# A change to a kernel

A Trainium2 kernel in Tile. Each change is traced through the code before it is run; then its result is given, and at the end why.

## The inputs

From the reference program:

~~~python
kernel_name = 'mk_xattn_seq_d2_seqx_r4_93c8c7'
~~~

The reference program's inputs, by name, type and shape:

~~~text
x: float32 [4, 512, 320]
ctx_768: float32 [4, 1601, 192]
L0_xattn_n1_g: float32 [320]
L0_xattn_n1_b: float32 [320]
L0_xattn_q1: float32 [320, 320]
L0_xattn_k1: float32 [320, 320]
L0_xattn_v1: float32 [320, 320]
L0_xattn_o1_w: float32 [320, 320]
L0_xattn_o1_b: float32 [320]
L0_xattn_n2_g: float32 [320]
L0_xattn_n2_b: float32 [320]
L0_xattn_q2: float32 [320, 320]
L0_xattn_k2: float32 [192, 320]
L0_xattn_v2: float32 [192, 320]
L0_xattn_o2_w: float32 [320, 320]
L0_xattn_o2_b: float32 [320]
L0_xattn_n3_g: float32 [320]
L0_xattn_n3_b: float32 [320]
L0_xattn_ff_w1: float32 [320, 2560]
L0_xattn_ff_b1: float32 [2560]
L0_xattn_ff_w2: float32 [1280, 320]
L0_xattn_ff_b2: float32 [320]
L1_xattn_n1_g: float32 [320]
L1_xattn_n1_b: float32 [320]
L1_xattn_q1: float32 [320, 320]
L1_xattn_k1: float32 [320, 320]
L1_xattn_v1: float32 [320, 320]
L1_xattn_o1_w: float32 [320, 320]
L1_xattn_o1_b: float32 [320]
L1_xattn_n2_g: float32 [320]
L1_xattn_n2_b: float32 [320]
L1_xattn_q2: float32 [320, 320]
L1_xattn_k2: float32 [192, 320]
L1_xattn_v2: float32 [192, 320]
L1_xattn_o2_w: float32 [320, 320]
L1_xattn_o2_b: float32 [320]
L1_xattn_n3_g: float32 [320]
L1_xattn_n3_b: float32 [320]
L1_xattn_ff_w1: float32 [320, 2560]
L1_xattn_ff_b1: float32 [2560]
L1_xattn_ff_w2: float32 [1280, 320]
L1_xattn_ff_b2: float32 [320]
~~~

## The kernel

This version passes the check below. Parts that the changes do not touch are left out, as marked.

~~~python
from collections import deque
from contextlib import ExitStack
import concourse.bass as bass
import concourse.tile as tile
from concourse import mybir
from concourse.masks import make_identity
from concourse._compat import with_exitstack
F32 = mybir.dt.float32
F32R = mybir.dt.float32r
I32 = mybir.dt.int32
AF = mybir.ActivationFunctionType
ALU = mybir.AluOpType
AX = mybir.AxisListType
PSUM = bass.MemoryType.PSUM
B, N, D = 4, 512, 320
S2, CTX = 1601, 192
H, DH = 20, 16
FF = 4 * D
L = 2
EPS = 1e-5
P = 128
NQ = N // P
G, HG = 5, 4
GD = HG * DH
SLOT = 32
GT = GD // SLOT
VW = DH + 1
NC2 = (S2 + P - 1) // P
DK = [(0, 0, 112), (1, 112, 112), (2, 224, 96)]
CK = [(0, 0, 96), (1, 96, 96)]
KB = CTX // 32
QT = (NC2 - 1) * 32
TAIL = S2 - 4 * QT
PIECE = (QT + 32) // 4
NHC = FF // P
AHEAD = 8
PARTS = [(0, 2 * HG), (2 * HG, H)]
FK = [(0, 0, P), (1, P, P)]
REST = D - 2 * P
NAMES = (
# ... lines 41 to 43 left out
    def __init__(self):
        self.at = {"PE": 0.0, "ACT": 0.0, "DVE": 0.0}
        self.free = [i * 1e-6 for i in range(8)]
        self.ready = [0.0] * 8
        self.bank_of = {}
        self.tiles = {}
        self.mode = None
        self.opens = {}
    def first(self):
        i = min(range(8), key=lambda i: self.free[i])
        assert self.free[i] < 1e8, self.bank_of
        return i
    def give(self, i, t):
        self.bank_of = {n: k for n, k in self.bank_of.items() if k != i}
        self.bank_of[t.tensor.name] = i
        self.opens[i] = self.free[i]
        self.free[i] = 1e9
    def unread(self, t):
        b = self.bank_of[t.tensor.name]
        self.free[b] = self.ready[b]
    def see(self, r):
        i = r.ins
        kind = type(i).__name__
        banks = {self.bank_of.get(x.bass_ap.tensor.name) for x in list(i.ins) + list(i.outs) if hasattr(x, "bass_ap")}
        banks.discard(None)
        sizes = []
        for x in list(i.outs) + list(i.ins):
            if hasattr(x, "bass_ap"):
                n = 1
                for _, k in list(x.ap)[1:]:
                    n *= k
                sizes.append(n)
        if kind == "InstMatmult":
            (b,) = banks
            mode = tuple(i.tile_size or (P, P))
            if mode != self.mode:
                self.at["PE"] = max([self.at["PE"], *self.tiles.values()]) + 0.25
                self.tiles, self.mode = {}, mode
            pos = tuple(i.tile_position or (0, 0))
            self.at["PE"] = max(self.at["PE"], self.opens.get(b, 0.0) + 0.1)
            one = i.ins[0].dtype == F32R
            cost = max(sizes[0] * (1 if one else 4) / 2280, 0.06)
            self.tiles[pos] = max(self.tiles.get(pos, 0.0), self.at["PE"]) + cost
            self.ready[b] = self.tiles[pos]
            return r
        eng = "ACT" if "Activat" in str(i.engine) else "DVE"
        n = max(sizes)
        cost, more, late = (0.112 + n / 1400, 0.14, 0.1) if eng == "ACT" else (0.042 + n / 960, 0.12, 0.17)
        start = max([self.at[eng]] + [self.ready[b] + late for b in banks])
        self.at[eng] = start + cost
        for b in banks:
            self.free[b] = start + cost + more
        return r
def slices(n, k):
    out, at = [], 0
    for i in range(k):
        w = n // k + (i < n % k)
        out.append((at, w))
        at += w
    return out
@with_exitstack
def kernel_body(ctx: ExitStack, tc: tile.TileContext, x, context, ws, out):
    nc = tc.nc
    dma = nc.sync.dma_start
    const = ctx.enter_context(tc.tile_pool(name="const", bufs=1))
    wpool = ctx.enter_context(tc.tile_pool(name="weights", bufs=1))
    one = ctx.enter_context(tc.tile_pool(name="one", bufs=1))
    two = ctx.enter_context(tc.tile_pool(name="two", bufs=2))
    three = ctx.enter_context(tc.tile_pool(name="three", bufs=3))
    dram = ctx.enter_context(tc.tile_pool(name="dram", bufs=1, space=bass.MemoryType.DRAM))
    ps = ctx.enter_context(tc.tile_pool(name="ps", bufs=1, space=PSUM))
    pace_of = Pace()
    see = pace_of.see
    def bank(name, shape=(P, 512)):
        i = pace_of.first()
        t = ps.tile(list(shape), F32, tag=f"bank{i}", name=name)
        pace_of.give(i, t)
        return t
    ctx.enter_context(tc.manual_schedule())
    ident = const.tile([P, P], F32, name="ident")
    make_identity(nc, ident)
    columns_of = const.tile([P, NC2 * H * VW + SLOT - VW], F32, name="vals")
    nc.gpsimd.memset(columns_of, 1.0)
    vals = columns_of[:, : NC2 * H * VW].rearrange("p (c h w) -> p c h w", h=H, w=VW)
    nmax = [const.tile([P, HG * NQ], F32, name=f"nmax{i}") for i in range(2)]
    kbuf = [const.tile([P, 4 * QT + P], F32, name=f"kT{i}") for i in range(4)]
    qbuf = [const.tile([P, 2, 2, N // 2], F32, name=f"q{i}") for i in range(4)]
    mrows = [const.tile([P, N], F32, name=f"m{i}") for i in range(2)]
    for m in mrows:
        nc.gpsimd.memset(m, 0.0)
    units_of = const.tile([P, P], F32, name="units")
    nc.gpsimd.memset(units_of, 1.0)
    fill = qbuf[3][:, 0].rearrange("p e n -> p (e n)")
    see(nc.vector.memset(fill, 1.0))
    xs = [const.tile([P, NQ, D], F32, name=f"x{b}") for b in range(B)]
    loaded = {}
    def load_x(b):
        src = x[b].rearrange("(c p) d -> p c d", p=P)
        def part(t):
            dma(out=xs[b][:, t], in_=src[:, t])
            loaded[b] = clock["round"] if t == NQ - 1 else 1 << 30
        return [lambda t=t: part(t) for t in range(NQ)]
    wself = wpool.tile([P, 9 * D], F32, name="wself")
    wq1, wk1, wv1 = (wself[:, i * 3 * D : (i + 1) * 3 * D].rearrange("p (k d) -> p k d", d=D) for i in range(3))
    wo = wpool.tile([P, 3, D], F32, name="wo")
    w1 = wpool.tile([P, 2, 2 * FF], F32, name="w1")
# ... lines 150 to 154 left out
    w1r = wpool.tile([P, FF], F32, name="w1r")
    w2 = wpool.tile([P, NHC, D], F32, name="w2")
# ... lines 157 to 164 left out
    own = const.tile([P, 7, N], F32, name="pr")
# ... lines 166 to 171 left out
    def place():
        these = places[at_place["kind"]]
        at_place["i"] = (at_place["i"] + 1) % len(these)
        return these[at_place["i"]]
    b1 = wpool.tile([P, 2 * NHC], F32, name="b1")
    brow = [wpool.tile([P, D], F32, name=f"brow{i}") for i in range(2)]
    lng = [wpool.tile([P, 3], F32, name=f"lng{i}") for i in range(3)]
    lnb = [wpool.tile([P, 3], F32, name=f"lnb{i}") for i in range(3)]
    loads = deque()
    def now(fs):
        for f in fs:
            f()
    def load_rows(t, w, chunks):
        return [lambda k=k, at=at, n=n: dma(out=t[:n, k, :], in_=w[at : at + n, :]) for k, at, n in chunks]
    def load_columns(t, v, chunks):
        with nc.allow_non_contiguous_dma(reason="a vector's elements go to partitions"):
            for k, at, n in chunks:
                dma(out=t[:n, k : k + 1], in_=v[at : at + n].rearrange("(p o) -> p o", o=1))
    def load_row(t, v):
        dma(out=t, in_=v.rearrange("(o d) -> o d", o=1).to_broadcast([P, D]))
    def load_bias(l, i):
        if i > 2:
            l, i = l + 1, i - 3
        if l < L:
            load_row(brow[(3 * l + i) % 2], ws[l][("o1_b", "o2_b", "ff_b2")[i]])
    def load_norm(l, i):
        for t, v in ((lng[i], ws[l][f"n{i + 1}_g"]), (lnb[i], ws[l][f"n{i + 1}_b"])):
            load_columns(t, v, FK if i == 2 else DK)
            if i == 2:
                for half in range(2):
                    load_columns(t[half * REST :], v, [(2, 2 * P, REST)])
    def load_self(l):
        return [lambda: load_norm(l, 0)] + [
            f for t, n in ((wq1, "q1"), (wk1, "k1"), (wv1, "v1")) for f in load_rows(t, ws[l][n], DK)
        ]
    def load_out(l, name):
        return load_rows(wo, ws[l][name], DK)
    def load_cross(l):
        def quarter(t, n, i):
            dma(out=t[i * 32 : (i + 1) * 32], in_=ws[l][n].rearrange("(k p) d -> p k d", p=32))
        return (
            [lambda: load_norm(l, 1)]
            + load_rows(wq2, ws[l]["q2"], DK)
            + load_rows(wv2, ws[l]["v2"], CK)
            + [lambda t=t, n=n, i=i: quarter(t, n, i) for t, n in ((wk_q, "k2"), (wv_q, "v2")) for i in range(4)]
        )
    def load_ff(l):
        def small():
            load_norm(l, 2)
            with nc.allow_non_contiguous_dma(reason="a vector's elements go to partitions"):
                dma(out=b1, in_=ws[l]["ff_b1"].rearrange("(c p) -> p c", p=P))
        return [small]
    def load_first(l):
        def last_rows(half):
            dma(
                out=w1r[half * REST : (half + 1) * REST, :],
                in_=ws[l]["ff_w1"][2 * P :, half * FF : (half + 1) * FF],
            )
        n = 2 * FF // 5
        second = ws[l]["ff_w2"].rearrange("(c p) f -> p c f", p=P)
        return (
            [
                lambda k=k, at=at, c=c: dma(out=w1[:, k, c : c + n], in_=ws[l]["ff_w1"][at : at + P, c : c + n])
                for k, at, _ in FK
                for c in range(0, 2 * FF, n)
            ]
            + [lambda half=half: last_rows(half) for half in range(2)]
            + [lambda c=c: dma(out=w2[:, c : c + 2], in_=second[:, c : c + 2]) for c in range(0, NHC, 2)]
        )
    class Unit:
        def __init__(self, l, kind, b, g):
            self.l, self.kind, self.b, self.g = l, kind, b, g
            self.cross = kind == "cross"
            self.nkeys = S2 if self.cross else N
            self.nch = (self.nkeys + P - 1) // P
            self.cols = [c * P for c in range(self.nch)]
            if self.cross:
                self.cols = [c % 4 * QT + c // 4 * P for c in range(self.nch - 1)] + [4 * QT]
            self.keyed = False
            self.slots = []
            self.kwhen = self.qwhen = None
            self.vmade = [0, 0]
            self.made = {"q": 0, "k": 0, "kv": 0}
            self.scored = 0
            self.valued = 0
            self.steps = 2 * self.nch if kind != "ff" else 2 * NHC + NQ
            self.before = self.other = None
            self.early = False
            self.own = {}
            self.pairs = self.hT = self.q = self.kvT = None
    units = []
    for l in range(L):
        for kind in ("self", "cross"):
            for b in range(B):
                for g in range(G):
                    units.append(Unit(l, kind, b, g))
        for b in range(B):
            units.append(Unit(l, "ff", b, 0))
    at = 0
    for i, u in enumerate(units):
        u.i = i
        u.start = at
        at += u.steps
    attn = [u for u in units if u.kind != "ff"]
    for i, u in enumerate(attn):
        u.n = i
        u.before = attn[i - 1] if i else None
        u.m = (i % (2 * B * G)) % (B * G)
        u.early = u.cross and u.m == 0
        if u.cross:
            u.kT, u.k0 = kbuf[(1, 2, 0, 3)[u.m % 4]], 0
            u.other = attn[i - (6 if u.m == 1 else 3 if u.m == 2 else 4)] if u.m else None
        else:
            part = u.m % 4 if u.m < B * G - 1 else 0
            u.kT, u.k0 = (kbuf[0], part * N) if part < 3 else (kbuf[2], 0)
            u.other = attn[i - 3] if u.m == B * G - 1 else attn[i - 4] if u.m > 3 or u.m == 3 and u.l else None
        u.qbuf = qbuf[i % 4]
        u.mrow = mrows[i % 2]
    chains = {n: deque() for n in ("divide", "project", "slots", "norm", "context", "early", "proj", "values")}
    clock = {"round": 0, "credit": 0.0, "lights": 0, "slots": 0, "tiles": None}
    ALIKE = ("project", "early", "proj", "values")
    LIGHT = 0.01
    stage = [0] * B
    start = {"on": True}
    def step_bank(shape, name):
        return bank(name, shape)
    def warm(n):
        ps = step_bank([P, 512], "wps")
        for _ in range(n):
            see(nc.tensor.matmul(ps[:, : 4 * P], lhsT=ident, rhs=fill, start=True, stop=True))
        pace_of.unread(ps)
    def yes():
        return True
    def add(chain, cost, f, due, ready=yes, soon=yes):
        chains[chain].append((cost if isinstance(cost, tuple) else (cost,), due, ready, soon, f))
    def late_by(n):
        if clock["tiles"] is None or sum(chains[n][0][0]) < 0.1:
            return 0
        return 0 if (n in ALIKE) == clock["tiles"] else 3
    def pick():
        heads = [
            (q[0][1] + late_by(n), n)
            for n, q in chains.items()
            if q and q[0][2]() and q[0][3]() and (q[0][0][0] != LIGHT or clock["lights"])
        ]
        return min(heads)[1] if heads else None
    def run(chain):
        costs, _, ready, _, f = chains[chain].popleft()
        assert ready(), chain
        f()
        clock["credit"] -= sum(costs)
    def pace():
        todo = []
        for q in chains.values():
            due = 1 << 30
            for costs, d, *_ in reversed(q):
                due = min(due, d)
                todo.append((due, sum(costs)))
        most = total = 0.0
        for due, cost in sorted(todo):
            total += cost
            most = max(most, total / max(1, due - clock["round"]))
        return most
    def next_cost():
        name = pick()
        return None if name is None else sum(chains[name][0][0])
    def tick():
        clock["round"] += 1
        clock["credit"] = max(-2.0, min(4.0, clock["credit"] + pace()))
    def steps(beside, lights=1):
        tick()
        clock["lights"], clock["slots"] = lights, 4
        clock["tiles"] = True if beside is None else None
        done = 0
        while True:
            name = pick()
            if name is None:
                break
            cost = sum(chains[name][0][0])
            if cost >= 0.1:
                share = (2.2, 1.1) if beside else (9.0, 9.0) if beside is False else (0.5, 0.75, 1.5)
                least = cost * share[done] if done < len(share) else 3.0
                if clock["credit"] < (3.0 if beside is False else least):
                    break
                done += 1
                if clock["tiles"] is not None:
                    clock["tiles"] = name in ALIKE
            run(name)
            if cost == LIGHT:
                clock["lights"] -= 1
            clock["slots"] -= name == "slots"
        clock["tiles"] = None
    def until(test, name):
        while not test():
            assert chains[name], name
            run(name)
    def guess_root(var):
        a, h, y, z = (two.tile([P, NQ], F32, tag=f"root{i}", name=f"root{i}") for i in range(4))
        see(nc.vector.tensor_scalar(a, var, EPS, None, ALU.add))
        see(nc.vector.tensor_scalar(
            z.bitcast(I32), a.bitcast(I32), 1, None, ALU.logical_shift_right
        ))
        see(nc.vector.tensor_scalar(y.bitcast(I32), z.bitcast(I32), -1, 0x5F3759DF, ALU.mult, ALU.add))
        eng = nc.vector if start["on"] else nc.gpsimd
        eng.tensor_scalar(h, a, -0.5, None, ALU.mult)
        return h, y, z
    def better_root(h, y, z):
        eng = nc.vector if start["on"] else nc.gpsimd
        eng.tensor_tensor(z, y, y, ALU.mult)
        eng.tensor_tensor(z, z, h, ALU.mult)
        eng.tensor_scalar(z, z, 1.5, None, ALU.add)
        eng.tensor_tensor(y, y, z, ALU.mult)
    hn_used = []
    readers = []
    def may_overwrite():
        return len(readers) < 2 or readers[-2]()
    def add_norm(l, b, i, put, done, due):
        xb = xs[b]
        s = {}
        def stats(t):
            if t == 0:
                hn_used.append(b)
                s["mv"] = two.tile([P, NQ, 2], F32, tag="mv", name="mv")
            st = three.tile([P, 6], F32, tag="st6", name="st6")
            see(nc.vector.bn_stats(st, xb[:, t, :]))
            see(nc.vector.bn_aggr(s["mv"][:, t, :], st))
        def root(step):
            if step == 0:
                s["root"] = guess_root(s["mv"][:, :, 1])
                s["rstd"] = s["root"][1]
            for _ in range(step + 1):
                better_root(*s["root"])
            s["round"] = clock["round"]
        def normalise(t):
            if t == 0:
                s["hn"] = one.tile([P, NQ, D + REST], F32, tag="hn", name="hn")
            for to, at, n in ((0, 0, D), (D, D - REST, REST))[: 1 + i // 2]:
                see(nc.vector.tensor_scalar(
                    s["hn"][:, t, to : to + n], xb[:, t, at : at + n],
                    s["mv"][:, t, 0:1], s["rstd"][:, t : t + 1], ALU.subtract, ALU.mult,
                ))
            s["round"] = clock["round"]
        def turn(k, at, n):
            if k == 0:
                s["hT"] = two.tile([P, 3, N], F32, tag="hT", name="hT")
                readers.append(done)
            ps = step_bank([P, N], "hps")
            n += REST if n == REST else 0
            for t in range(NQ):
                see(nc.tensor.transpose(ps[:n, t * P : (t + 1) * P], s["hn"][:, t, at : at + n], ident))
            if start["on"] and k == 1:
                see(nc.vector.tensor_scalar(
                    s["hT"][:n, k, :], ps[:n, :],
                    lng[i][:n, k : k + 1], lnb[i][:n, k : k + 1], ALU.mult, ALU.add,
                ))
            else:
                see(nc.scalar.activation(
                    s["hT"][:n, k, :], ps[:n, :], AF.Identity,
                    bias=lnb[i][:n, k : k + 1], scale=lng[i][:n, k : k + 1],
                ))
            for t in ((0,), (1,), (2, 3))[k]:
                nc.gpsimd.tensor_tensor(xb[:, t, :], xb[:, t, :], brow[(3 * l + i) % 2], ALU.add)
            if k == 2:
                hn_used.pop()
                put(s["hT"])
        for t in range(NQ):
            add(
                "norm", LIGHT, lambda t=t: stats(t), due - 22 + t,
                (lambda: stage[b] == 3 * l + i and not hn_used and b in loaded) if t == 0 else yes,
                (lambda: b == 0 or clock["round"] >= loaded[b] + 5) if t == 0 else yes,
            )
        for step in range(2):
            add(
                "norm", 0.0 if step else LIGHT, lambda step=step: root(step), due - 18 + step, yes,
                (lambda: clock["round"] > s["round"]) if step else yes,
            )
        for t in range(NQ):
            add(
                "norm", LIGHT, lambda t=t: normalise(t), due - 13 + t, yes,
                (lambda: clock["round"] >= s["round"] + 1) if t == 0 else yes,
            )
        for k, at, n in (DK if i < 2 else FK + [(2, 2 * P, REST)]):
            add(
                "norm", 0.58, lambda k=k, at=at, n=n: turn(k, at, n), due - 6 + 2 * k,
                may_overwrite if k == 0 else yes, lambda: clock["round"] >= s["round"] + 1,
            )
    CGRP = [(c0, min(2, NC2 - c0)) for c0 in range(0, NC2, 2)]
    ctx_in = {}
    def load_context(b, i):
        c0, n = CGRP[i]
        t = ctx_room[i % 2]
        rows = min(S2, (c0 + n) * P) - c0 * P
        full = rows // P
        if full:
            dma(
                out=t[:, :full, :],
                in_=context[b, c0 * P : (c0 + full) * P, :].rearrange("(c p) d -> p c d", p=P),
            )
        if rows % P:
            see(nc.vector.memset(t[rows % P // SLOT * SLOT :, full, :], 0.0))
            dma(out=t[: rows % P, full, :], in_=context[b, (c0 + full) * P : S2, :])
        ctx_in[b, i] = t, clock["round"]
    saved = [dram.tile([P, KB, QT + 32], F32, name=f"ctxT{b}") for b in range(B)]
    saved_tail = [dram.tile([CK[0][2], 2, TAIL], F32, name=f"tail{b}") for b in range(B)]
    def add_context(l, b, put, due, free):
        s = {}
        def tiles():
            s["cT"] = one.tile([P, KB, QT + 32], F32, tag="ctxT", name="ctxT")
            s["tail"] = one.tile([CK[0][2], 2, TAIL], F32, tag="tail", name="tail")
        def later(n):
            return lambda: clock["round"] >= s["round"] + n
        def load(k):
            if k == 0:
                tiles()
                dma(out=s["tail"], in_=saved_tail[b])
            dma(out=s["cT"][:, k : k + 2, :], in_=saved[b][:, k : k + 2, :])
            s["round"] = clock["round"]
        def save(k):
            dma(out=saved[b][:, k, :], in_=s["cT"][:, k, :])
            s["round"] = clock["round"]
        if l:
            for k in range(0, KB, 2):
                add("context", 0.0, lambda k=k: load(k), due - 14 + k, free if k == 0 else yes, later(2) if k else yes)
            add("context", 0.0, lambda: put(s), due - 2, yes, later(4))
            return
        def turn(i):
            if i == 0:
                tiles()
            c0, n = CGRP[i]
            t, _ = ctx_in.pop((b, i))
            for c in range(n):
                at = (c0 + c) * 32
                see(nc.vector.transpose(s["cT"][:, :, at : at + 32], t[:, c, :]))
            if i + 2 < len(CGRP):
                load_context(b, i + 2)
            if i + 1 == len(CGRP):
                s["last"] = t
        def tail():
            ps = step_bank([P, 2, P], "cps")
            for k, at, w in CK:
                see(nc.tensor.transpose(ps[:w, k, :TAIL], s["last"][:TAIL, 0, at : at + w], ident[:TAIL, :TAIL]))
            w = CK[0][2]
            see(nc.scalar.copy(s["tail"], ps[:w, :, :TAIL]))
            s["round"] = clock["round"]
            put(s)
        for i in range(len(CGRP)):
            add(
                "context", LIGHT, lambda i=i: turn(i), due - 2 * (len(CGRP) - i), free if i == 0 else yes,
                lambda i=i: clock["round"] >= ctx_in[b, i][1] + 4,
            )
        add("context", 0.3, tail, due)
        add("context", 0.0, lambda: dma(out=saved_tail[b], in_=s["tail"]), due, yes, later(2))
        for k in range(KB):
            add("context", 0.0, lambda k=k: save(k), due, yes, later(2))
    def lead(u):
        if u.i == 0:
            return 0
        return units[u.i - (AHEAD - 1 if u.early else 2 if u.m == 0 else 1)].start
    def tiles_of(n):
        return [(f, min(SLOT, n - f)) for f in range(0, n, SLOT)]
    held = {"open": 0}
    def split(x, high):
        eng = nc.vector if start["on"] else nc.gpsimd
        eng.tensor_scalar(high.bitcast(F32R), x, 1.0, None, ALU.mult)
        eng.tensor_tensor(x, x, high, ALU.subtract)
    def rows_of(t, s):
        return t.rearrange("(r s) n -> s r n", s=2)[s]
    groups = {"stage": deque(), "kstage": deque()}
    def empty(kind, left):
        while len(groups[kind]) > left:
            g = groups[kind].popleft()
            while g:
                g.popleft()()
    def stages(kind="stage"):
        empty(kind, 1)
        if kind == "kstage":
            kstage.reverse()
            return kstage[0]
        t = two.tile([P, 2, N // 2], F32, tag="stage", name="stage")
        return [t[:, e] for e in range(2)] + [t]
    def slots_soon(us, fs, name, kind="stage"):
        fs = list(fs)
        done = fs.pop()
        def last():
            done()
            for u in us:
                setattr(u, name, -9 if start["on"] else clock["round"])
        group = deque(fs + [last])
        groups[kind].append(group)
        for u in us:
            u.slots.append(group)
        if start["on"]:
            empty(kind, 0)
        for _ in tuple(group):
            add("slots", 0.0, lambda: group and group.popleft()(), clock["round"] + 3, yes, ready_at(clock["round"] + 2))
    def ready_at(r):
        return lambda: clock["slots"] > 0 and clock["round"] >= r
    def add_proj(u):
        wq, wk = wq2 if u.cross else wq1, wk1
        chain = "early" if u.early else "proj"
        due = lead(u) - (6 if u.cross else 10)
        keys_due, apart = (
            (units[u.i - 4].start, 8) if u.early else (lead(u) - 5, 3) if u.m == 1 else (due - 10, 4)
        ) if u.cross else (due, 0)
        tiles = [
            (
                i,
                slice((i * GT + f) * SLOT, (i * GT + f + 1) * SLOT),
                slice(u.g * GD + f * SLOT, u.g * GD + (f + 1) * SLOT),
            )
            for i in range(2)
# ... lines 583 to 585 left out
        if u.g == 0:
            last = units[u.before.i - u.before.g] if u.before else None
            def free():
                return last is None or last.made["kv" if last.cross else "k"] == G and last.vmade[1] == last.nch
            if u.cross and not u.early:
                add_context(u.l, u.b, lambda s: u.own.update(kv=s["cT"], tail=s["tail"]), keys_due - 3 * apart - 2, free)
            def hold_context():
                until(lambda: "kv" in u.own, "context")
                u.kvT = u.own["kv"]
            def hold():
                until(lambda: "h" in u.own, "norm")
                u.hT = u.own["h"]
                if not u.cross:
                    u.kvT = u.own["h"]
            if u.cross:
                add(chain, 0.0, hold_context, keys_due - 3 * apart - 2, yes, lambda: "kv" in u.own)
            else:
                add(chain, 0.0, hold, due - 4, yes, lambda: "h" in u.own)
        parts = 2 if u.cross else 1
        made = {}
        def queries(part):
            w = N // 2 // parts
            at = [i * (N // 2) + part * w for i in range(2)]
            ps = step_bank([P, 512], "qps")
            for k, _, n in DK:
                for i, to, gs in tiles:
                    see(nc.tensor.matmul(
# ... lines 613 to 621 left out
            cols = slice(part * w, (part + 1) * w)
            see(nc.scalar.mul(low[:, cols], ps[:, :w], DH**-0.5))
            split(low[:, cols], high[:, cols])
            if part < parts - 1:
                return
            def move(s, i):
                queue = (nc.sync, nc.scalar)[s] if start["on"] else nc.sync
                queue.dma_start(
                    out=rows_of(u.qbuf[:, i].rearrange("p e n -> p (e n)"), s),
                    in_=both[i * GD : (i + 1) * GD].rearrange("p e n -> p (e n)"),
                )
# ... lines 633 to 635 left out
        def keys():
            ps = step_bank([P, 512], "kps")
            w = N // 2
            for k, _, n in DK:
                for i, to, gs in tiles:
                    see(nc.tensor.matmul(
# ... lines 642 to 650 left out
            def move(e, i):
                queue = (nc.sync, nc.scalar)[i] if start["on"] else nc.sync
                queue.dma_start(
                    out=rows_of(u.kT[:, u.k0 + i * w : u.k0 + (i + 1) * w], e),
                    in_=(high, low)[e][i * GD : (i + 1) * GD, :],
                )
# ... lines 657 to 666 left out
        def keys_of_context(i):
# ... lines 668 to 684 left out
            def move(e, v, at, where, tail):
                to = rows_of(v.kT, e)
                part = (high, low)[e][where : where + GD]
                if tail:
                    dma(out=to[:, 4 * QT :].rearrange("d (a w) -> d a w", a=4), in_=part[:, :, QT - at :])
                    return
                full = to[:, : 4 * QT].rearrange("d (a w) -> d a w", a=4)
                w = min(PIECE, QT - at)
                dma(out=full[:, :, at : at + w], in_=part[:, :, :w])
            fs = [
                lambda e=e, piece=piece, tail=tail: move(e, *piece, tail)
                for piece in pieces[i] for e in range(2) for tail in range(1 + (piece[1] + PIECE > QT))
            ]
            last = i + 1 == len(pieces)
            if last:
                fs.append(lambda: first.made.update(kv=first.made["kv"] + len(mates)))
                for v in mates:
                    v.keyed = True
            slots_soon(mates, fs, "kwhen" if last else "kpart", "kstage")
        def unread():
            return u.n < 4 or attn[u.n - 4].scored == attn[u.n - 4].nch
        def free():
            return all(v.other is None or v.other.scored == v.other.nch for v in mates or [u])
        def add_queries():
            if u.g == 0 and u.cross:
                add(chain, 0.0, hold, due - 4, yes, lambda: "h" in u.own)
            for part in range(parts):
                add(chain, (0.05 + 0.427 / parts,) * 3, lambda part=part: queries(part), units[u.i - 2].start if u.early else due - 2, unread)
        if not u.cross:
            if u.i:
# ... lines 715 to 718 left out
        else:
            for i in range(len(pieces) if mates else 0):
                after = (3 - i) * apart if len(pieces) == 4 else (1 - i) * 2 * apart
                add(chain, 1.1, lambda i=i: keys_of_context(i), keys_due - after, free)
            add_queries()
    def add_values(u):
        tail_k = CK if u.cross else DK
        wv = wv2 if u.cross else wv1
        def values(i, c):
            h0, h1 = PARTS[i]
            w = (h1 - h0) * DH
            ps = step_bank([P, 512], "vps")
            r = TAIL if u.cross else P
            source = u.own["tail"] if u.cross else u.kvT
            at = 0 if u.cross else c * P
            for k, _, n in tail_k:
                for f, m in tiles_of(r):
                    see(nc.tensor.matmul(
                        ps[f : f + m, :w],
                        lhsT=source[:n, k, at + f : at + f + m],
                        rhs=wv[:n, k, h0 * DH : h1 * DH],
                        start=(k == 0),
                        stop=(k == len(tail_k) - 1),
                    ))
            see(nc.scalar.copy(vals[:r, c, h0:h1, 0:DH], ps[:r, :w].rearrange("p (h d) -> p h d", d=DH)))
            u.vmade[i] += 1
        def values_of_context(i, s):
            h0, h1 = PARTS[i]
            w = (h1 - h0) * DH
            pss = [bank("vps") for _ in range(4)]
            for k in range(KB):
                for a, ps in enumerate(pss):
                    rows = slice(a * SLOT, (a + 1) * SLOT)
                    see(nc.tensor.matmul(
                        ps[:, :w],
                        lhsT=u.kvT[rows, k, s * P : (s + 1) * P],
                        rhs=wv_q[rows, k, h0 * DH : h1 * DH],
                        start=(k == 0),
                        stop=(k == KB - 1),
                    ))
            for a, ps in enumerate(pss):
                see((nc.vector.tensor_copy if a % 2 else nc.scalar.copy)(
                    vals[:, 4 * s + a, h0:h1, 0:DH], ps[:, :w].rearrange("p (h d) -> p h d", d=DH)
                ))
            u.vmade[i] += 4
        for i, g in enumerate((0, 2)):
            user = attn[u.n - (4, 1)[i]] if u.n else None
            w = (PARTS[i][1] - PARTS[i][0]) * DH
            def free(c, user=user):
                return u.kvT is not None and (user is None or user.valued > min(c, user.nch - 1))
            for s in range((NC2 - 1) // 4 if u.cross else 0):
                add(
                    "values", 0.2 + w / 100, lambda i=i, s=s: values_of_context(i, s),
                    units[u.i + g].start + (4 * s - 12 if i else 8 * s), lambda s=s, free=free: free(4 * s + 3),
                )
            for c in (NC2 - 1,) if u.cross else range(u.nch):
                add(
                    "values", 0.15 + w / 600 * len(tail_k), lambda i=i, c=c: values(i, c),
                    units[u.i + g].start + 2 * c, lambda c=c, free=free: free(c),
                )
    def max_pairs(u):
# ... lines 780 to 783 left out
        u.pm = two.tile([P, NQ, HG, ns], F32, tag="pm", name="pm") if ns > 1 else None
        def passes(heads, outs, t, keys):
            def one_pass(e):
                for j, out in zip(heads, outs):
                    rows = slice(j * SLOT, (j + 1) * SLOT)
                    see(nc.tensor.matmul(
                        out,
                        lhsT=u.q[rows, t // 2, e, t % 2 * P : (t % 2 + 1) * P].bitcast(F32R),
                        rhs=u.kT[rows, keys].bitcast(F32R),
                        start=(e == 0),
                        stop=(e == 1),
                    ))
            return [lambda e=e: one_pass(e) for e in range(2)]
        def full_two(heads, t, s):
            pss = [bank("sps") for _ in heads]
            if ns == 1:
                to = u.nm.rearrange("p (j t) -> p j t", t=NQ)[:, :, t]
            else:
                to = u.pm[:, t, :, s]
            def reduce():
                for j, ps in zip(heads, pss):
                    see(nc.vector.tensor_reduce(to[:, j : j + 1], ps, AX.X, ALU.max, negate=(ns == 1)))
            keys = slice(u.k0 + s * 512, u.k0 + (s + 1) * 512)
            return passes(heads, pss, t, keys), reduce
        def rest_two(heads):
            w = rest + rest % 2
            pss = [bank("sps") for _ in heads]
            todo = [
                f
                for t in range(NQ)
                for f in passes(
                    heads, [ps[:, t * w : (t + 1) * w] for ps in pss], t, slice(u.nkeys - w, u.nkeys),
                )
            ]
            def reduce():
                for j, ps in zip(heads, pss):
                    see(nc.vector.tensor_reduce(
                        u.pm[:, :, j, full], ps[:, : NQ * w].rearrange("p (t w) -> p t w", w=w), AX.X, ALU.max
                    ))
            return todo, reduce
        pairs = [
            deque([lambda heads=heads, t=t, s=s: full_two(heads, t, s)] for s in range(full) for t in range(NQ))
            for heads in ((2, 3), (0, 1))
        ]
        if rest:
            for q, heads in zip(pairs, ((2, 3), (0, 1))):
                q.append([lambda heads=heads: rest_two(heads)])
        return pairs
    def max_reduce(u):
        if u.pm is not None:
            see(nc.vector.tensor_reduce(
                u.nm.rearrange("p (j t) -> p t j", t=NQ), u.pm, AX.X, ALU.max, negate=True
            ))
    def max_end(u):
        both = two.tile([P, SLOT], F32, tag="nm2", name="nm2")
        turned = two.tile([P, SLOT], F32, tag="turned", name="turned")
        high, low = (both.rearrange("p (j e t) -> p e j t", j=HG, e=2)[:, e] for e in range(2))
        nm = u.nm.rearrange("p (j t) -> p j t", t=NQ)
        see(nc.vector.tensor_scalar(high.bitcast(F32R), nm, 1.0, None, ALU.mult))
        see(nc.vector.tensor_tensor(low, nm, high, ALU.subtract))
        see(nc.vector.transpose(turned, both))
        to = u.mrow.rearrange("(n s) (t i r) -> s i n t r", s=DH, t=NQ, r=SLOT)[0]
        for i in range(P // SLOT):
            queue = (nc.sync, nc.scalar)[i % 2] if start["on"] else nc.sync
            queue.dma_start(out=to[i], in_=turned[i * SLOT : (i + 1) * SLOT, :])
    def add_finish(u):
        when = [clock["round"]]
        def since(i, n):
            return lambda: len(when) > i and clock["round"] >= when[i] + n
        turned = one.tile([P, N // SLOT, SLOT], F32, tag="oturn", name="oturn")
        def sums():
            see(nc.vector.transpose(turned.rearrange("p b s -> p (b s)"), u.o))
            u.rd = two.tile([P, N // SLOT], F32, tag="rd", name="rd")
            see(nc.vector.reciprocal(u.rd, turned[:, :, DH]))
            when.append(clock["round"])
        def divide():
            see(nc.vector.tensor_tensor(
                turned[:, :, :DH], turned[:, :, :DH],
                u.rd.rearrange("p (b o) -> p b o", o=1).to_broadcast([P, N // SLOT, DH]), ALU.mult,
            ))
            see(nc.vector.transpose(u.o, turned.rearrange("p b s -> p (b s)")))
            when.append(clock["round"])
        def turn():
            if u.g == 0:
                held["outT"] = two.tile([P, 3, N], F32, tag="aT", name="aT")
            for j in range(HG):
                f = u.g * GD + j * DH
                k = next(k for k, at, n in DK if at <= f < at + n)
                row = f - DK[k][1]
                dma(out=held["outT"][row : row + DH, k, :], in_=u.o[j * SLOT : j * SLOT + DH, :])
            if u.g == G - 1:
                end(held["outT"])
        def project(aT, t, part):
            cols = slice(part * D // 2, (part + 1) * D // 2)
            ps = step_bank([P, 512], "ops")
            for k, at, n in DK:
                for f, m in tiles_of(P):
                    see(nc.tensor.matmul(
                        ps[f : f + m, : D // 2],
                        lhsT=aT[:n, k, t * P + f : t * P + f + m],
                        rhs=wo[:n, k, cols],
                        start=(k == 0),
                        stop=(k == 2),
                    ))
            see(nc.vector.tensor_tensor(xs[u.b][:, t, cols], ps[:, : D // 2], xs[u.b][:, t, cols], ALU.add))
        def end(aT):
            now = clock["round"]
            held["open"] += 1
            for t in range(NQ):
                for part in range(2):
                    add(
                        "project", (0.317,) * 3, lambda t=t, part=part: project(aT, t, part),
                        now + 6 + u.nch * t + u.nch // 2 * part, yes, lambda: clock["round"] >= now + 3,
                    )
            add("project", 0.0, done, now + 6 + u.nch * NQ)
        def done():
            held["open"] -= 1
            after(u)
        r = when[0]
        add("divide", LIGHT, sums, r - 20, yes, since(0, 3))
        add("divide", LIGHT, divide, r - 20, yes, since(1, 1))
        add("divide", 0.0, turn, r - 20, lambda: u.g or held["open"] < 2, since(2, 1))
    late = []
    def flush():
        for f in late:
            f()
        late.clear()
    def round_of(scores, maxima):
        todo = [f() for f in scores] + [f() for f in maxima]
        for i in range(max((len(passes) for passes, _ in todo), default=0)):
            for passes, _ in todo:
                if i < len(passes):
                    passes[i]()
        for _, then in todo:
            then()
    def main(u, give, nxt):
        pr = {}
        if at_place["kind"] != u.kind:
            at_place.update(kind=u.kind, i=min(at_place["i"], len(mine) - 1))
        def score(c, j):
            r = min(P, u.nkeys - c * P)
            rows = slice(j * SLOT, (j + 1) * SLOT)
            st = bank("st")
            keys = u.kT[rows, u.k0 + u.cols[c] : u.k0 + u.cols[c] + r].bitcast(F32R)
            def product(e):
                see(nc.tensor.matmul(st[:r, :], lhsT=keys, rhs=u.q[rows, :, e].bitcast(F32R), start=(e == 0), stop=False))
            def less_maximum():
                see(nc.tensor.matmul(
                    st[:r, :],
                    lhsT=units_of[rows, :r].bitcast(F32R),
                    rhs=u.mrow[rows, :].bitcast(F32R),
                    start=False,
                    stop=True,
                ))
            def exponential():
                p = place()
                see(nc.scalar.activation(p[:r], st[:r], AF.Exp))
                pr[c, j] = p
            return [lambda: product(0), lambda: product(1), less_maximum], exponential
        last = nxt is None or nxt.kind == "ff"
        def values(c):
            if u.g in (0, 2):
                until(lambda: units[u.i - u.g].vmade[u.g // 2] > c, "values")
            ps = bank("av")
            r = min(P, u.nkeys - c * P)
            for j in range(HG):
                head = (c * H + u.g * HG + j) * VW
                see(nc.tensor.matmul(
                    ps[j * SLOT : (j + 1) * SLOT, :],
                    lhsT=columns_of[:r, head : head + SLOT],
                    rhs=pr.pop((c, j))[:r, :],
                    start=True,
# ... lines 956 to 958 left out
            if c == 0:
                u.o = three.tile([P, N], F32, tag="o", name="o")
# ... lines 961 to 963 left out
            else:
                vo = place()
                see(nc.scalar.copy(vo, ps))
                nc.gpsimd.tensor_tensor(u.o, u.o, vo, ALU.add)
            if u.valued == u.nch:
                add_finish(u)
        for c in range(u.nch):
            extra = []
            if last:
                round_of([lambda j=j: score(c, j) for j in range(HG)], [])
                tick()
            else:
# ... lines 976 to 984 left out
            flush()
            late.append(lambda c=c: values(c))
            steps(None, 1 if extra or c == u.nch - 1 else 2)
            for i, e in enumerate(extra[1:]):
                if i and next_cost() is not None:
# ... lines 990 to 996 left out
    ff_read = []
    norms = deque(u for u in units if u.g == 0)
    def add_norms(i):
        while norms and norms[0].i <= i + (1 if norms[0].kind == "ff" else AHEAD + 1 if norms[0].early else 6):
            u = norms.popleft()
            if u.kind == "ff":
                add_norm(u.l, u.b, 2, lambda t, u=u: setattr(u, "hT", t), lambda u=u: u in ff_read, u.start - 4)
            else:
                def done(u=u):
                    return u.made["q"] == G and (u.cross or u.made["k"] == G and u.vmade[1] == u.nch)
                due = lead(u) - 10
                add_norm(u.l, u.b, int(u.cross), lambda t, u=u: u.own.update(h=t), done, due)
    def ff_main(u, give, nxt):
        done = 0
        def beside(room, n):
            nonlocal done
            if room:
                for extra in give(done, True)[1]:
                    round_of([], extra)
            done += n
            if done == u.steps - 1 and nxt is not None and nxt.kind != "ff":
                max_reduce(nxt)
                max_end(nxt)
            steps(True)
            for _ in range(n - 1):
                steps(False)
        hc = one.tile([P, 5, N], F32, tag="ctxT", name="hid")
        hid = [hc[:, i, :] for i in range(5)]
        def full(c, pss, ahead):
            for i, ps in enumerate(pss):
                for k, at, n in FK:
                    see(nc.tensor.matmul(
                        ps,
                        lhsT=w1[:, k, i * FF + c * P : i * FF + (c + 1) * P],
                        rhs=u.hT[:, k, :],
                        start=ahead and k == 0,
                        stop=not ahead and k == 1,
                    ))
        def rests(c, pss, ahead):
            for e in range(2):
                for i, ps in enumerate(pss[e]):
                    rows = slice(i * REST, (i + 1) * REST)
                    see(nc.tensor.matmul(
                        ps,
                        lhsT=w1r[rows, (c + e) * P : (c + e + 1) * P],
                        rhs=u.hT[rows, 2, :],
                        start=ahead,
                        stop=not ahead,
                    ))
        def gate(c, pss):
            gl = mine[5 + c % 2]
            see(nc.scalar.activation(gl, pss[1], AF.Gelu, bias=b1[:, NHC + c : NHC + c + 1]))
            if c >= len(hid):
                hid.append(mine[c - 5])
            see(nc.vector.scalar_tensor_tensor(hid[c], pss[0], b1[:, c : c + 1], gl, ALU.add, ALU.mult))
        def banks():
            return [[bank("fps"), bank("fps")] for e in range(2)]
        pss = None
        for c in range(0, NHC, 2):
# ... lines 1056 to 1059 left out
            for e in range(2):
                if e or ahead:
                    beside(ahead and not e, 2)
                full(c + e, pss[e], not ahead)
# ... lines 1064 to 1087 left out
    EARLY = 7
    def before(u):
        if u.kind == "cross" and u.g == 1 and u.b + 1 < B or u.kind == "self" and u.m == EARLY - 2:
            b = u.b + 1 if u.cross else 0
            if u.l == 0:
                load_context(b, 0)
                load_context(b, 1)
        if u.kind == "ff" and u.b == 0 and u.l + 1 < L:
            loads.extend(load_self(u.l + 1))
        if u.kind == "cross" and u.m == B * G - 1:
            loads.extend(load_first(u.l))
        if u.kind == "self" and u.m == EARLY:
            add_context(u.l, 0, lambda s: units[u.i - u.m + B * G].own.update(kv=s["cT"], tail=s["tail"]), u.start + 36, yes)
    def after(u):
        stage[u.b] += 1
        if u.b == B - 1:
            load_bias(u.l, ("self", "cross", "ff").index(u.kind) + 2)
            if u.kind == "self":
                loads.extend(load_out(u.l, "o2_w"))
            if u.kind == "cross" and u.l + 1 < L:
                loads.extend(load_out(u.l + 1, "o1_w"))
            if u.l + 1 < L:
                if u.kind == "ff":
                    loads.extend(load_cross(u.l + 1))
                    loads.extend(load_ff(u.l + 1))
    def left(v):
        return sum(map(len, v.pairs))
    def at_hand(v):
        return not (v.qwhen is None or v.kwhen is None) and clock["round"] >= max(v.qwhen, v.kwhen) + 3
    def at_once(v):
        chain = "early" if v.early else "proj"
        until(lambda: v.q is not None and v.keyed, chain)
        for group in v.slots:
            while group:
                group.popleft()()
# ... lines 1123 to 1134 left out
        def give(h, alone=False):
# ... lines 1136 to 1219 left out
_INS = ["x", "ctx_768"] + [f"L{l}_xattn_{n}" for l in range(L) for n in NAMES]
def kernel(**inputs):
# ... lines 1222 to 1228 left out
    for name in _INS:
        a = _np.ascontiguousarray(inputs[name])
        arrays[f"in_{name}_dram"] = a
        args[name] = nc.dram_tensor(
            f"in_{name}_dram", a.shape, _mybir.dt.from_np(a.dtype), kind="ExternalInput"
        ).ap()
    y = nc.dram_tensor("out_0_dram", (B, N, D), F32, kind="ExternalOutput").ap()
# ... lines 1236 to 1241 left out
~~~

## The check

Each version is built for the chip and then run in the instruction-level simulator with its race detector on. The run must end, and the outputs must be finite and agree with the reference within bounds. A version can fail by a data race, a semaphore race, a deadlock, NaN or inf, wrong values, a read of memory that it has not written, or a refusal by the build. The simulator fills memory that was never written with NaN and refuses most reads of bytes that still belong to an earlier tile. Tile gives a tile its slot at its first write; tiles of one tag take their slots in the order in which the code first writes them, while other ready work may be reordered; a deadlock over slots is found when the kernel is built. The race detector takes semaphore waits and drains, with what follows from them, as order. Queue order serves between TensorE's matmuls and transposes, except in the row-tile case below; on another engine it does not order a compute instruction's write after an earlier compute instruction's read, whatever the distance. It also counts as data races, when nothing orders them, two engines on one PSUM bank and 32-partition quadrant, reads included; two matmuls from different row tiles of one tiling mode into one bank and quadrant; and two Pool instructions in which different Q7 cores both read or both write the same 16 partitions, the cores being counted from each operand's start partition. A wait on an engine's compute instruction covers its earlier compute instructions. Most reads of SBUF or PSUM bytes last written under another tensor's name are refused, padding included.

## Change 1, to the kernel above

~~~diff
--- before.py
+++ after.py
@@ -287,7 +287,7 @@
             u.other = attn[i - 3] if u.m == B * G - 1 else attn[i - 4] if u.m > 3 or u.m == 3 and u.l else None
         u.qbuf = qbuf[i % 4]
         u.mrow = mrows[i % 2]
-    chains = {n: deque() for n in ("divide", "project", "slots", "norm", "context", "early", "proj", "values")}
+    chains = {n: deque() for n in ("divide", "over", "project", "slots", "norm", "context", "early", "proj", "values")}
     clock = {"round": 0, "credit": 0.0, "lights": 0, "slots": 0, "tiles": None}
     ALIKE = ("project", "early", "proj", "values")
     LIGHT = 0.01
@@ -473,6 +473,7 @@
         ctx_in[b, i] = t, clock["round"]
     saved = [dram.tile([P, KB, QT + 32], F32, name=f"ctxT{b}") for b in range(B)]
     saved_tail = [dram.tile([CK[0][2], 2, TAIL], F32, name=f"tail{b}") for b in range(B)]
+    sums_of, one_over = ([dram.tile([H, N], F32, name=f"{n}{b}") for b in range(B)] for n in ("sums", "over"))
     def add_context(l, b, put, due, free):
         s = {}
         def tiles():
@@ -847,22 +848,7 @@
             queue = (nc.sync, nc.scalar)[i % 2] if start["on"] else nc.sync
             queue.dma_start(out=to[i], in_=turned[i * SLOT : (i + 1) * SLOT, :])
     def add_finish(u):
-        when = [clock["round"]]
-        def since(i, n):
-            return lambda: len(when) > i and clock["round"] >= when[i] + n
-        turned = one.tile([P, N // SLOT, SLOT], F32, tag="oturn", name="oturn")
-        def sums():
-            see(nc.vector.transpose(turned.rearrange("p b s -> p (b s)"), u.o))
-            u.rd = two.tile([P, N // SLOT], F32, tag="rd", name="rd")
-            see(nc.vector.reciprocal(u.rd, turned[:, :, DH]))
-            when.append(clock["round"])
-        def divide():
-            see(nc.vector.tensor_tensor(
-                turned[:, :, :DH], turned[:, :, :DH],
-                u.rd.rearrange("p (b o) -> p b o", o=1).to_broadcast([P, N // SLOT, DH]), ALU.mult,
-            ))
-            see(nc.vector.transpose(u.o, turned.rearrange("p b s -> p (b s)")))
-            when.append(clock["round"])
+        now = clock["round"]
         def turn():
             if u.g == 0:
                 held["outT"] = two.tile([P, 3, N], F32, tag="aT", name="aT")
@@ -871,8 +857,40 @@
                 k = next(k for k, at, n in DK if at <= f < at + n)
                 row = f - DK[k][1]
                 dma(out=held["outT"][row : row + DH, k, :], in_=u.o[j * SLOT : j * SLOT + DH, :])
+            dma(
+                out=sums_of[u.b][u.g * HG : (u.g + 1) * HG],
+                in_=u.o.rearrange("(j s) n -> s j n", s=SLOT)[DH],
+            )
             if u.g == G - 1:
-                end(held["outT"])
+                held["open"] += 1
+                divide(held["outT"])
+        def divide(aT):
+            s = {"round": clock["round"]}
+            room = one.tile([P, N], F32, tag="oturn", name="oturn")
+            w = H * N // P
+            every = sums_of[u.b].rearrange("h n -> (h n)").rearrange("(p w) -> p w", w=w)
+            each = one_over[u.b].rearrange("h n -> (h n)").rearrange("(p w) -> p w", w=w)
+            def then(n, f, cost=0.0):
+                def g():
+                    f()
+                    s["round"] = clock["round"]
+                add("over", cost, g, now - 20, yes, lambda: clock["round"] >= s["round"] + n)
+            def times(k, n):
+                nc.gpsimd.tensor_tensor(aT[:n, k, :], aT[:n, k, :], room[:n], ALU.mult)
+            def spread(k, at, n):
+                dma(
+                    out=room[:n],
+                    in_=one_over[u.b][at // DH : (at + n) // DH].rearrange("h (o n) -> h o n", o=1).to_broadcast(
+                        [n // DH, DH, N]
+                    ),
+                )
+            then(3, lambda: dma(out=room[:, :w], in_=every))
+            then(3, lambda: see(nc.vector.reciprocal(room[:, :w], room[:, :w])), LIGHT)
+            then(1, lambda: dma(out=each, in_=room[:, :w]))
+            for k, at, n in DK:
+                then(3, lambda k=k, at=at, n=n: spread(k, at, n))
+                then(2, lambda k=k, n=n: times(k, n))
+            then(1, lambda: end(aT))
         def project(aT, t, part):
             cols = slice(part * D // 2, (part + 1) * D // 2)
             ps = step_bank([P, 512], "ops")
@@ -888,7 +906,6 @@
             see(nc.vector.tensor_tensor(xs[u.b][:, t, cols], ps[:, : D // 2], xs[u.b][:, t, cols], ALU.add))
         def end(aT):
             now = clock["round"]
-            held["open"] += 1
             for t in range(NQ):
                 for part in range(2):
                     add(
@@ -899,10 +916,7 @@
         def done():
             held["open"] -= 1
             after(u)
-        r = when[0]
-        add("divide", LIGHT, sums, r - 20, yes, since(0, 3))
-        add("divide", LIGHT, divide, r - 20, yes, since(1, 1))
-        add("divide", 0.0, turn, r - 20, lambda: u.g or held["open"] < 2, since(2, 1))
+        add("divide", 0.0, turn, now - 20, lambda: u.g or held["open"] < 2, lambda: clock["round"] >= now + 3)
     late = []
     def flush():
         for f in late:
~~~

### Trace

1. The diff in order.
   - `chains` gains "over", placed after "divide".
   - `sums_of` and `one_over` are new: four DRAM tiles each, `[H, N]` = [20, 512], named sums0..3 and over0..3, in pool `dram`.
   - `add_finish` loses `sums` and the per-unit `divide`, with tag "rd" and the per-unit "oturn" tile.
   - `turn` adds a DMA of the sum rows to `sums_of`. At g = 4 it counts `held["open"]` up and calls the new `divide(aT)`.
   - `divide` queues ten steps on "over" with a `[P, N]` tile under tag "oturn".
   - `end` loses its `held["open"] += 1`.
   - The closing `add` calls become one, for `turn`, after `now + 3`.

2. Does `u.o` hold the sum in the row that is now sent out? The product uses `lhsT=columns_of[:r, head : head + SLOT]` with VW = 17. Columns 0..15 are values, column 16 is the 1.0 from `nc.gpsimd.memset(columns_of, 1.0)`, and 17..31 belong to what follows. Each head j thus has values in partitions 32j..32j+15 and its sum in 32j+16. `u.o.rearrange("(j s) n -> s j n", s=SLOT)[DH]` takes partitions 16, 48, 80 and 112, shape [4, 512]. The partition stays in the leading dim of a DMA pattern, so the Trainium skill's rule against partition steps in later dims is kept. The target is rows 4g..4g+3: 0..3, then 4..7, lastly 16..19. All 20 rows are written before `every` is read.

3. Do the reshapes agree? w = 20·512/128 = 80, so `every` and `each` are [128, 80] over 10240 elements, the same map in and out. `room[:, :80]` is written by a DMA, then read and written in place by `reciprocal`, an fp32 SBUF operation on VectorE. Then `each` fills all 10240 values of `one_over[u.b]`.

4. Does the spread put head h's reciprocal in its 16 rows of aT? `turn` places f = 64g + 16j, which is 16 times head 4g + j, at row f − at of chunk k. For DK, the heads taken are 0..6, 7..13 and 14..19. The broadcast shapes are [7,16,512], [7,16,512] and [6,16,512], against `room[:n]` of [112,512] and [96,512]. Partition p gets head at/16 + p//16, which agrees. The rank differs between the two sides, but counts and order match. A zero step in a source is allowed: the Trainium skill's DMA page says a source may repeat.

5. Is `times` legal? It is a Pool `tensor_tensor`, both operands in SBUF, fp32, starting at partition 0. Each core meets only its own 16 partitions, across all three chunks and against earlier Pool work. Bytes of `room[:n]` come from the spread of the same tile, and aT rows 0..n−1 from the head DMAs of all five units. No unwritten byte is read.

6. What orders the DMAs? The DMA page states that two DMAs on one queue are not ordered, so sums0 written by five DMAs and then read needs semaphores. These are pool tiles whose accesses Tile tracks, as are `room` and aT; the round counts only choose issue times. The same tracking covers `sums_of[b]` rewritten by the next attention, and spread k+1 overwriting `room` after `times(k)`. The removed waits in `since` were issue conditions of the same kind, not semaphores.

7. Can the "oturn" slot lock? bufs is 1, and `room` is made in `divide` and first written by the first "over" step. The chain is first-in, first-out: the previous user's `times(2)` is issued before the next user's first load. So the old tile has no reader left to issue. The tile is 2 KiB, the size of the one it replaces.

8. Can aT, with two slots, lock? `held["open"]` now rises in the same call that formerly reached `end`, and `done` still lowers it. The g = 0 turn needs `held["open"] < 2`. The latency, however, grows: waits 3, 3, 1, then (3, 2) three times, then 1 give at least 23 rounds before `end`.

9. Does that delay block `turn` so long that tag "o" with three slots runs out? In self-attention a unit takes 8 rounds. Unit 4's turn comes about round 44, its `end` about 74, as chain steps run only every second round here, and `done` is due at 74 + 6 + 16 = 96. Unit 9's turn opens the second about 84. Unit 10 is the next g = 0 with both possibly open, and its turn is ready about 92. Its o slot is wanted by unit 13 about round 107. So 96 comes 4 rounds after 92, and some 11 further rounds remain. Cross batches take 130 rounds against roughly 30 + 58 open, which is ample.

10. Do later norms assert? `until` on "norm" asserts `stage[b] == 3 * l + i`. For early cross b = 0, self b = 0 finishes near 96, while its queries are due at the start two units before cross, round 144. That has room.

11. The tightest place is ff b = 3. Cross b = 3 ends at about ff b = 0's start, taken as 0. Turn comes near 4, `end` near 28, and projections are due 34, 40, 47, 53, 60, 66, 73 and 79, while ff b = 3 starts at 72. Would a forced norm then meet the wrong stage? `pace` counts the ff b = 3 norm items, due 50 to 66, even while they are not ready. Their cost of about 1.8 enters the credit, and `pick` takes only ready heads, so the projections spend it. Near round 60 the prefix due by 62 already asks for more than one unit per round, rising as items become overdue. With `steps(True)` needing about 2.1 credit for a cost of 0.951, the last projections come out near 66 to 70. That is before 72, with a small margin. The lines that force the norm are left out, so this estimate cannot be made exact.

12. Do names and dispatch hold? `now` inside `add_finish` shadows the helper `now(fs)` only locally, and `end` has its own. `add("over", cost, ...)` makes a tuple, as `pick` needs. A cost of 0.0 passes the light test. `see` on the reciprocal finds no bank and updates only DVE time. No PSUM access is added.

13. Weighing: layout, coverage, engines and slots all close. Dividing after the head DMAs and before the projection is the same arithmetic, with finite sums. The riskiest new access is the DRAM round trip through `one_over`, closed by dependency tracking on pool tiles and by `each` covering every element. The remaining risk is the 23-round delay meeting a stage assertion at ff b = 3, which the pacing appears to absorb. The forecast is that it passes.

Verdict before the run: it passes the check (chance of passing: 73 in 100).

### Result

The version passed the check. It also gave the right result on a Trainium2 chip.

## Why change 1 passed

A near version deadlocked:

~~~text
DeadlockException: Deadlock detected!
Tile o_2816 (needed by I-2817, InstTensorCopy from kernel.py::975) is waiting for a slot of tag 'o' (without tag= or offset=, a tile's tag is its name) of pool 'three' (bufs=3); all of that tag's slots are held by o_1965, o_2240, o_2515.
Tile sps_2874 (needed by I-2878, InstMatmult from kernel.py::790) is waiting for a slot of tag 'bank7' of pool 'ps' (bufs=1); all of that tag's slots are held by av_2811.
If the tiles on a line above must be live at the same time, raise bufs= for their tag or give some of them another tag.
  line 1251, in kernel: with _tile.TileContext(nc) as tc:
~~~

From that version to this one:

~~~diff
--- before.py
+++ after.py
@@ -288,5 +288,5 @@
         u.qbuf = qbuf[i % 4]
         u.mrow = mrows[i % 2]
-    chains = {n: deque() for n in ("divide", "project", "slots", "norm", "context", "early", "proj", "values")}
+    chains = {n: deque() for n in ("divide", "over", "project", "slots", "norm", "context", "early", "proj", "values")}
     clock = {"round": 0, "credit": 0.0, "lights": 0, "slots": 0, "tiles": None}
     ALIKE = ("project", "early", "proj", "values")
@@ -875,5 +875,5 @@
                     f()
                     s["round"] = clock["round"]
-                add("divide", cost, g, now - 20, yes, lambda: clock["round"] >= s["round"] + n)
+                add("over", cost, g, now - 20, yes, lambda: clock["round"] >= s["round"] + n)
             def times(k, n):
                 nc.gpsimd.tensor_tensor(aT[:n, k, :], aT[:n, k, :], room[:n], ALU.mult)
~~~

The easiest break was the three-slot tag 'o'. `add_finish` gives back a unit's `u.o` only when that unit's `turn` is issued, and `run` and `pick` touch only the front of a chain. The new steps wait at least 3 + 3 + 1 + 3·(3 + 2) + 1 = 23 rounds, while a self-attention unit takes 8. The line that keeps it right is `add("over", cost, g, ...)` with "over" in `chains`: later turns stay in "divide" and pass the slow steps.

The near version had `add("divide", cost, g, ...)`. Unit 4's turn, near round 44, appended the ten steps to "divide", and the turns of units 5 and 6, ready near 52 and 60, queued behind them until about 74; unit 7's turn is not ready before about 68. Unit 8 first writes its `o` near 67, by the count that gave 107 for unit 13, and for that needs unit 5's slot. The rounds alone put unit 5's turn near 74, after that write near 67; the message shows that the slot was not given back in time. The message fits: o_2816 waits while o_1965, o_2240 and o_2515 hold all slots (likely units 5, 6 and 7; the message does not name them). Under `tc.manual_schedule()` the freeing turn is likely written after the blocked copy. The line on sps_2874, waiting for bank7 held by av_2811, looks like a consequence: that bank's product is likely what I-2817 copies. The rule comes from the chain code and the message.

The trace in hindsight. The forecast was right, but the deciding protection was never named. Step 9 examined tag "o" only against `held["open"] < 2`; its 44, 74, 96, 92 and 107 recount. It did not ask whether the 23-round steps stand in front of later turns. Step 1 listed "over" without weighing it, and step 7 used the first-in, first-out order only for "oturn".

Step 11 is false in "due 50 to 66": the norm's due is 72 − 4 = 68, so `stats` starts at 46 and the last `turn` is due at 66. Its finish of "66 to 70" is an estimate that rests on left-out `ff_main` lines. The pass settles that doubt and the slot doubts of steps 7 to 9 for this build.

To carry over. When slow, waiting steps are added to a first-in, first-out work queue, count how many rounds they hold back later entries, and compare that with the slots of the tile those entries release.
